# A change to a kernel

A Trainium2 kernel in raw Bass. Each change is traced through the code before it is run; then its result is given, and at the end why.

## The inputs

From the reference program:

~~~python
kernel_name = 'mk_metaformer_d1_conv_nhwc1024_r4_d81d26'
~~~

The reference program's inputs, by name, type and shape:

~~~text
x: float32 [1, 64, 32, 256]
L0_conv_pairs: float32 [1, 32, 32, 32]
L0_conv_ln_m_g: float32 [64]
L0_conv_ln_m_b: float32 [64]
L0_conv_ln_p_g: float32 [32]
L0_conv_ln_p_b: float32 [32]
L0_conv_Wq: float32 [64, 64]
L0_conv_Wk: float32 [64, 64]
L0_conv_Wv: float32 [64, 64]
L0_conv_Wg: float32 [64, 64]
L0_conv_bg: float32 [64]
L0_conv_Wb: float32 [32, 8]
L0_conv_Wo: float32 [64, 64]
L0_conv_bo: float32 [64]
L0_ffn_router_w: float32 [256, 8]
L0_ffn_router_b: float32 [8]
L0_ffn_gate_w: float32 [8, 256, 512]
L0_ffn_gate_b: float32 [8, 512]
L0_ffn_up_w: float32 [8, 256, 512]
L0_ffn_up_b: float32 [8, 512]
L0_ffn_down_w: float32 [8, 512, 256]
L0_ffn_down_b: float32 [8, 256]
~~~

## The kernel

This version passes the check below. Parts that the changes do not touch are left out, as marked.

~~~python
import concourse.bass as bass
from concourse import mybir
from contextlib import ExitStack
D_MODEL = 64
N_SEQ = 32
L_COL = 256
HEADS = 8
D_HEAD = D_MODEL // HEADS
P_DIM = 32
EXPERTS = 8
FF = 512
P = 128
N_HALF = N_SEQ // 2
QUADS = N_HALF // 4
L_HALF = L_COL // 2
GROUP = 4
CHUNK = 16
PAIR = 2 * CHUNK
PAIRS = L_COL // PAIR
TOK = CHUNK * N_SEQ
VCOL = D_HEAD + 1
Q_SCALE = float(D_HEAD) ** -0.5
TOKENS = D_MODEL * N_SEQ
TILES = TOKENS // P
TOP_K = 2
SLOTS = P
BLOCKS = (TOKENS * TOP_K + EXPERTS * (SLOTS - 1)) // SLOTS
BODY = (BLOCKS - 3) // 4
W_EXP = 2 * 2 * FF + (FF // P) * L_COL
W_PIECE = W_EXP // 3
ASSIGN = TILES * TOP_K
PIECES = 4
PIECE = ASSIGN // PIECES
EPS_COL = 1e-6
EPS_TOK = 1e-5
def build(nc, x, pairs, ln_m_g, ln_m_b, ln_p_g, ln_p_b, Wq, Wk, Wv, Wg, bg, Wb, Wo, bo,
          router_w, router_b, gate_w, gate_b, up_w, up_b, down_w, down_b, out):
    fp32, fp16, i32 = mybir.dt.float32, mybir.dt.float16, mybir.dt.int32
    ALU, ACT, AX = mybir.AluOpType, mybir.ActivationFunctionType, mybir.AxisListType
    ctx = ExitStack()
    with ctx:
        def sb(name, shape, dt=fp32):
            return ctx.enter_context(nc.sbuf_tensor(name, shape, dt))
        def sem(name):
            return ctx.enter_context(nc.semaphore(name))
# ... lines 46 to 48 left out
        w_stage = sb("w_stage", [P, 3, W_PIECE])
# ... lines 50 to 52 left out
        e_t = sb("e_t", [P, 2, 2, TOK])
        v_t = sb("v_t", [P, 2, 8 * HEADS * GROUP * VCOL])
        gate = sb("gate", [P, 2, 2 * 4 * D_MODEL])
        g_pre = sb("g_pre", [P, 2 * 4 * D_MODEL])
        att_n = sb("att_n", [P, 4, 2, D_MODEL])
        att_t = sb("att_t", [P, TOK])
        v_flat = v_t[:].rearrange("p a b -> p (a b)")
        proj, att = (v_flat[:, 3072 + TOK * i:3072 + TOK * (i + 1)] for i in range(2))
        q_hi, q_lo, k_hi, k_lo = (z_two[:, i, TOK * k:TOK * (k + 1)] for i in range(2) for k in range(2))
        ident = sb("ident", [P, P])
        ident_h = sb("ident_h", [P, P], fp16)
        ones_h = sb("ones_h", [P, P], fp16)
        w_hi = sb("w_hi", [P, 4 * D_MODEL], fp16)
        w_lo = sb("w_lo", [P, 4 * D_MODEL], fp16)
        bias_t = sb("bias_t", [64, 2 * P], fp16)
        pick = sb("pick", [64, P], fp16)
        head_mask = sb("head_mask", [P, GROUP])
        kb_head = sb("kb_head", [P, GROUP])
        small = sb("small", [P, 218])
        small_i = sb("small_i", [P, 2], i32)
        maxes = sb("maxes", [P, 2, 2 * CHUNK])
        rden = sb("rden", [P, 2, 32])
        wo_half2 = sb("wo_half2", [P, 2, D_MODEL])
        center = gate[:, 1, 0:P]
        before = k_lo[:, 384:512]
        banks = ctx.enter_context(nc.psum_tensor("bank", [P, 8, 512], fp32))
        bank = [banks[:, i, :] for i in range(8)]
# ... lines 80 to 90 left out
        par_flat = spare[1][:, 2048:]
        x_col = [t[:, 1024 * i:1024 * (i + 1)].rearrange("p (n l) -> p n l", n=4)
                 for t, i in ((et_flat, 0), (et_flat, 1), (z_words, 1))]
        x_col = [[t[:, n, :] for n in range(4)] for t in x_col]
        x_col.append([t[:, L_COL * n:L_COL * (n + 1)] for t in (gate[:, 0, :], att_t) for n in range(2)])
        squares = [se_flat[:, 512 * h:512 * (h + 1)] for h in range(2)]
        z_tok = [se_flat[:, 1024 + 512 * h:1024 + 512 * (h + 1)] for h in range(2)]
        z_parts = [z_words.bitcast(fp16)[:, 1024 * h:1024 * (h + 1)].rearrange("p (t s d) -> p t s d", t=8, s=2) for h in range(2)]
        w_raw = par_flat[:, 0:256]
        w_fold = par_flat[:, 256:512]
        pair_g = par_flat[0:32, 512:544]
        pair_b = par_flat[0:32, 544:576]
        wb_sb = par_flat[0:32, 768:776]
        pr = [spare[0][0:32, 1024 * i:1024 * (i + 1)].rearrange("p (i c) -> p i c", c=P_DIM) for i in range(3)]
        pair_s = att_n[0:32].rearrange("p u c v -> p (u c v)")
        bn = g_pre[:, 0:96].rearrange("p (n s) -> p n s", s=6)
        bn2 = g_pre[:, 128:320].rearrange("p (n s) -> p n s", s=12)
        mv = small[:, 0:32].rearrange("p (n s) -> p n s", s=2)
        neg_mean = g_pre[:, 96:112]
        g_col, b_col, bo_col, bg_col, qb_col, kb_col, vb_col, gb_col = (small[:, 144 + i:145 + i] for i in range(8))
        v_tile = [v_t[:, i, :].rearrange("p (t h b c) -> p t h b c", t=8, h=HEADS, b=GROUP) for i in range(2)]
        N_TABLES = 11
        N_CONST, N_PAR, N_CENTER, N_ONES, N_PREP = 10, 18, 5, 2 + 2 * 4, 1 + 1 + 1 + 1 + 2
        var_col, sd_col, rs_col, tmp_col = (small[:, 32 + 16 * i:48 + 16 * i] for i in range(4))
        sum_tok, var_tok, sd_tok = (small[:, 96 + 16 * i:112 + 16 * i] for i in range(3))
        rs_tok, tmp_tok = (small[:, 160 + 16 * i:176 + 16 * i] for i in range(2))
        rw_sb = small[:, 192:208].rearrange("p (c e) -> p c e", c=2)
        rb_row = small[:, 208:216]
        spare_row = small[:, 216:217]
        minus_mean = gate[:, 1, P:2 * P]
        wo_half = g_pre[:, 128:192]
        z_flat = z_stack[:].rearrange("p l n -> p (l n)")
# ... lines 123 to 128 left out
        ws_flat = w_stage[:].rearrange("p k w -> p (k w)")
        def two(flat, at, size, dt=None, parts=None):
            out2 = []
            for i in range(2):
                t = flat[:, at + size * i:at + size * (i + 1)]
                t = t.bitcast(dt) if dt else t
                out2.append(t.rearrange("p (c t) -> p c t", c=parts) if parts else t)
            return out2
# ... lines 137 to 184 left out
        def steps(eng, signal):
            count = [0]
            def step(ins):
                ins.then_inc(signal, 1)
                count[0] += 1
                eng.wait_ge(signal, count[0])
                return count[0]
            return step
        names = """
            const_p const_v z_in0 z_in1 dve_step x_in0 x_in1 x_in2 x_in3 par_in pairs_in pair_par_in r_in
            w_in0 w_in1 w_in2 w_prep ones_ready pair_v pool_pair root_in root_out table_loaded
            stats_ready mean_ready negm_ready xcol_dve xcol_act cen_ready sq_ready
            ztok_ready zhi_ready zlo_ready zlo_last ztr_ready zst0 zst1 zst_last
            pe_prep pe_bias vec_copied bias_copied
            q_ps k_ps v_ps g_ps s_ps av_ps at_ps wo_ps
            q_ready k_ready max_ready sub_ready exp_ready et_ready v_ready
            rden_ready norm_ready gate_ready gate_one gated_ready x1_ready w_hi_done w_hi_pool w_lo_done
            rw_ready rt_ps rt_sb logit_ps lt_ready lt_ps rs_ready xn_act xn_pool rows_out x1_out
            route_p sel_ready route_ps shift_ready prob_ready den_ready wfirst_ready w_ready
            block_ready values_pool place_ready tab_ps tables_ready bias_rows up_rows zero_ready pad_out
            x_got0 x_got1 xt_ps xh_ready xl_ready gu_ps gadd_ready silu_ready uadd_ready
            h_ready ht_ps hh_ready hl_ready y_ps yadd_ready y_ready y_landed0 y_landed1 landed_ready""".split()
        s = {n: sem(n) for n in names}
        token_rows = nc.dram_tensor("token_rows", (TOKENS, L_COL), fp32, kind="Internal").ap()
        block = ctx.enter_context(nc.Block())
        x_view = x[0].rearrange("d (h n) l -> h d n l", h=2)
        @block.sync
        def _(sp):
# ... lines 213 to 216 left out
            for h in range(2):
                rows = slice(64 * h, 64 * h + 64)
                for k, w in enumerate((Wq, Wk, Wv, Wg)):
                    sp.dma_start(w_raw[rows, 64 * k:64 * k + 64], w).then_inc(s["par_in"], 16)
                for col, v in ((g_col, ln_m_g), (b_col, ln_m_b), (bo_col, bo), (bg_col, bg)):
                    sp.dma_start(col[rows, :], v.rearrange("(d a) -> d a", a=1)).then_inc(s["par_in"], 16)
                sp.dma_start(wo_half[rows, :], Wo).then_inc(s["par_in"], 16)
            sp.dma_start(rw_sb, router_w.rearrange("(c p) e -> p c e", p=P)).then_inc(s["r_in"], 16)
            sp.dma_start(rb_row, router_b.partition_broadcast(P)).then_inc(s["r_in"], 16)
            def load_weights(e):
                parts = (gate_w[e].rearrange("(c p) i -> p c i", p=P), up_w[e].rearrange("(c p) i -> p c i", p=P),
                         down_w[e].rearrange("(c p) l -> p c l", p=P))
                for k in range(3):
                    if e >= 1:
                        if k < 2:
                            sp.wait_ge(s["w_hi_done"], 2 * (e - 1) + k + 1)
                        sp.wait_ge(s["w_lo_done"], 3 * (e - 1) + k + 1)
                    c = 2 if k < 2 else 4
                    sp.dma_start(w_stage[:, k, :].rearrange("p (c i) -> p c i", c=c),
                                 parts[k]).then_inc(s[f"w_in{k}"], 16)
            def copy_tokens(j):
                if j >= 4:
                    sp.wait_ge(s["g_ps"], j - 1)
                sp.dma_start(z_pair[j % 2], z_flat[:, PAIR * N_SEQ * j:PAIR * N_SEQ * (j + 1)])\
                    .then_inc(s[f"z_in{j % 2}"], 16)
# ... lines 242 to 252 left out
            for part in range(2):
                sp.wait_ge(s["x1_ready"], 1 + PAIRS // 2 * (part + 1))
                cols = slice(L_HALF * part, L_HALF * (part + 1))
                for h in range(2):
# ... lines 257 to 287 left out
        def _(pool):
            const = steps(pool, s["const_p"])
            def eye(t):
                const(pool.memset(t, 0.0))
                const(pool.affine_select(out=t, in_=t, compare_op=ALU.not_equal, fill=1.0, base=0,
                                         pattern=[[-1, t.shape[1]]], channel_multiplier=1))
            eye(ident[:])
            eye(ident_h[:])
            for h in range(2):
                rows = pick[32 * h:32 * h + 32, :].rearrange("p (u n) -> p u n", u=4)
                const(pool.memset(rows, 0.0))
                const(pool.affine_select(out=rows, in_=rows, compare_op=ALU.not_equal, fill=1.0, base=0,
                                         pattern=[[0, 4], [-1, N_SEQ]], channel_multiplier=1))
            const(pool.memset(wo_half2[:], 0.0))
            const(pool.iota(small_i[:, 0:1], pattern=[[0, 1]], base=0, channel_multiplier=1))
            mean_b = pair_s[:, 0:32].unsqueeze(2).broadcast_to([32, N_SEQ, P_DIM])
            rstd_b = pair_s[:, 64:96].unsqueeze(2).broadcast_to([32, N_SEQ, P_DIM])
            pair = steps(pool, s["pool_pair"])
            pool.wait_ge(s["pair_v"], 1)
            pair(pool.tensor_tensor(pr[0], pr[0], mean_b, ALU.subtract))
            pair(pool.tensor_tensor(pr[1], pr[0], pr[0], ALU.mult))
            prep = steps(pool, s["w_prep"])
            prep(pool.memset(w_lo[64:128, :], 0.0))
            ones = steps(pool, s["ones_ready"])
            for b in range(2):
# ... lines 313 to 321 left out
            def prepare_weights():
                pool.wait_ge(s["par_in"], 16 * N_PAR)
                prep(pool.tensor_scalar(w_fold, w_raw, g_col, None, ALU.mult))
            def split_weights():
                prep(pool.tensor_tensor(w_lo[0:64, :], w_fold[0:64, :], w_hi[0:64, :], ALU.subtract))
                for b in range(2):
                    rows = slice(64 * b, 64 * b + 64)
                    prep(pool.tensor_scalar(wo_half2[rows, b, :], wo_half[rows, :], 0.5, None, ALU.mult))
            for q in range(QUADS):
                for h in range(2 if q < QUADS - 1 else 1):
                    t = 2 * q + h
                    pool.wait_ge(s["zhi_ready"], t + 1)
                    pool.tensor_tensor(z_parts[h][:, :, 1, :], z_tok[h].rearrange("p (t d) -> p t d", t=8),
                                       z_parts[h][:, :, 0, :], ALU.subtract).then_inc(s["zlo_ready"], 1)
                if q == 0:
                    prepare_weights()
                if q == 1:
                    prep(pool.tensor_copy(w_hi[:], w_fold))
                if q == 2:
                    split_weights()
            def gate_plus_one(j):
                pool.wait_ge(s["gate_ready"], j + 1)
                pool.tensor_scalar(gate[:, j % 2, :], gate[:, j % 2, :], 1.0, None, ALU.add).then_inc(s["gate_one"], 1)
            def weights_low(e, pieces):
                for k in pieces:
                    pool.wait_ge(s["w_hi_done"], 2 * e + k + 1)
                    hi = w_exp[:, bass.ds(e * 2 * W_EXP + k * W_PIECE, W_PIECE)]
                    lo = w_exp[:, bass.ds(e * 2 * W_EXP + W_EXP + k * W_PIECE, W_PIECE)]
                    pool.tensor_tensor(lo, w_stage[:, k, :], hi, ALU.subtract).then_inc(s["w_lo_done"], 1)
            def weights_split(e):
                k = 2
                pool.wait_ge(s[f"w_in{k}"], 16 * (e + 1))
                pool.tensor_copy(w_exp[:, bass.ds(e * 2 * W_EXP + k * W_PIECE, W_PIECE)], w_stage[:, k, :])\
                    .then_inc(s["w_hi_pool"], 1)
                pool.wait_ge(s["w_hi_pool"], e + 1)
                hi = w_exp[:, bass.ds(e * 2 * W_EXP + k * W_PIECE, W_PIECE)]
                lo = w_exp[:, bass.ds(e * 2 * W_EXP + W_EXP + k * W_PIECE, W_PIECE)]
                pool.tensor_tensor(lo, w_stage[:, k, :], hi, ALU.subtract).then_inc(s["w_lo_done"], 1)
            def pool_step(j):
                if j == 0:
                    gate_plus_one(0)
                weights_low(j, [0])
                if j + 1 < PAIRS:
                    gate_plus_one(j + 1)
                weights_low(j, [1])
                weights_split(j)
            for j in range(PAIRS):
                pool_step(j)
            pool.wait_ge(s["x1_ready"], 1 + PAIRS)
            n_r = [0]
            def table(ins):
                ins.then_inc(s["route_p"], 1)
                n_r[0] += 1
                pool.wait_ge(s["route_p"], n_r[0])
            table(pool.memset(ws_flat[:, 0:L_COL], 0.0))
# ... lines 377 to 391 left out
            for n in range(TILES - 4, TILES):
                pool.tensor_scalar(xn[:, n, :], x_rows[:, n, :], mv[:, n, 0:1], rs_col[:, n:n + 1],
                                   ALU.subtract, ALU.mult).then_inc(s["xn_pool"], 1)
            pool.wait_ge(s["prob_ready"], 1)
            pool.tensor_scalar(r_den, r_exp, 1.0, None, ALU.add).then_inc(s["den_ready"], 1)
            weight = steps(pool, s["w_ready"])
            pool.wait_ge(s["wfirst_ready"], 1)
# ... lines 399 to 402 left out
            for piece in range(PIECES):
                if piece == PIECES // 2:
                    pool.tensor_tensor(r_values[:, TILES:, 0:BLOCKS], r_block[:, TILES:, :],
                                       tid_f.unsqueeze(2).broadcast_to([P, TILES, BLOCKS]), ALU.mult)                        .then_inc(s["values_pool"], 1)
                cols = slice(PIECE * piece, PIECE * (piece + 1))
                for part, w in ((1, r_wh), (2, r_wl)):
# ... lines 409 to 415 left out
            def gather(b):
                if b >= 2:
                    pool.wait_ge(s["xt_ps"], b - 1)
                pool.indirect_dma_start(xg[b % 2], None, token_rows,
                                        bass.IndirectOffsetOnAxis(t_gather[:, b:b + 1], 0))\
                    .then_inc(s[f"x_got{b % 2}"], 16)
            def scatter(b):
                landed = [pool.value_load(t_landed[i][0:1, b:b + 1], min_val=16, max_val=8 * BLOCKS + 8)
                          for i in range(2)] if b >= 2 else []
                pool.wait_ge(s["y_ready"], b + 1)
                if b == 1:
                    pool.wait_ge(s["y_landed0"], 16)
                for i in range(len(landed)):
                    pool.wait_ge(s[f"y_landed{i}"], landed[i])
                pool.indirect_dma_start(out, bass.IndirectOffsetOnAxis(t_scatter[:, b:b + 1], 0), yw[b % 2], None,
                                        compute_op=ALU.add).then_inc(s[f"y_landed{b % 2}"], 16)
# ... lines 432 to 440 left out
        def _(pe):
            def keep_warm(count, free_bank=bank[7]):
                for _ in range(count):
                    pe.matmul(free_bank[:], ident_h[:], ones_h[:].unsqueeze(1).broadcast_to([P, 4, P]),
                              start=True, stop=True)
            def fold_vectors():
                pe.wait_ge(s["par_in"], 16 * N_PAR)
                for h in range(2):
                    for k in range(4):
                        pe.matmul(bank[7][64 * h:64 * h + 64, k:k + 1], w_raw[0:64, 64 * k:64 * k + 64],
                                  b_col[0:64, :], start=True, stop=True)
                pe.wait_ge(s["r_in"], 32)
                for c in range(2):
                    mm = pe.matmul(bank[7][:, 8:16], minus_mean, rw_sb[:, c, :], start=(c == 0), stop=(c == 1))
                mm.then_inc(s["pe_prep"], 1)
            def pair_bias():
                pe.wait_ge(s["pair_v"], 3)
                out_v = bank[2][0:32, 0:HEADS * N_SEQ].rearrange("p (h i) -> p h i", i=N_SEQ)
                for i in range(N_SEQ):
                    mm = pe.matmul(out_v[:, :, i], pr[2][:, i, :], wb_sb, start=True, stop=True)
                mm.then_inc(s["pe_bias"], 1)
            def centre(q):
# ... lines 463 to 466 left out
                if q == 0:
                    pe.wait_ge(s["const_v"], N_CENTER)
                for h in range(2):
                    if q == 3:
# ... lines 471 to 476 left out
            def stack_tokens(q):
                for h in range(2):
# ... lines 479 to 488 left out
                    mm.then_inc(s["ztr_ready"], 1)
            pe.wait_ge(s["const_p"], N_CONST)
            pe.wait_ge(s["const_v"], N_CENTER)
            centre(0)
            centre(1)
# ... lines 494 to 503 left out
            def tokens_of(j, par):
                return z_flat[:, PAIR * N_SEQ * j:PAIR * N_SEQ * (j + 1)] if isinstance(j, int) else z_pair[par]
            def project(j, z, first=False):
                if first:
                    pe.wait_ge(s["w_prep"], N_PREP)
                    pe.wait_ge(s["zst0"], QUADS)
                    pe.wait_ge(s["zst1"], QUADS - 1)
                    pe.wait_ge(s["zst_last"], 1)
                else:
                    pe.wait_ge(s["v_ready"], GROUP * j)
                    pe.wait_ge(s["gate_ready"], j)
                for k, ready in ((0, "q_ps"), (1, "k_ps")):
                    for w, st in ((w_hi, True), (w_lo, False)):
                        for c in range(2):
                            mm = pe.matmul(bank[4 + k][64 * c:64 * c + 64, :], w[:, 64 * k:64 * k + 64],
                                           z[:, TOK * c:TOK * c + TOK], start=st, stop=not st)
                    mm.then_inc(s[ready], 1)
            def values(j, z):
                pe.wait_ge(s["q_ready"], j + 1)
                for t in range(8):
                    for w, st in ((w_hi, True), (w_lo, False)):
                        mm = pe.matmul(bank[4][:, D_MODEL * t:D_MODEL * t + D_MODEL],
                                       z[:, P * t:P * t + P], w[:, 128:192], start=st, stop=not st)
                mm.then_inc(s["v_ps"], 1)
            def gates(j, z):
                pe.wait_ge(s["k_ready"], GROUP * (j + 1))
                for w, st in ((w_hi, True), (w_lo, False)):
                    for c in range(2):
                        mm = pe.matmul(bank[5][64 * c:64 * c + 64, :], w[:, 192:256],
                                       z[:, TOK * c:TOK * c + TOK]
                                       .rearrange("p (q u n) -> p u q n", q=4, u=4), start=st, stop=not st)
                mm.then_inc(s["g_ps"], 1)
            def scores(j, par, first=False):
                pe.wait_ge(s["k_ready"], GROUP * (j + 1))
                if not first:
# ... lines 539 to 554 left out
                mm.then_inc(s["s_ps"], 1)
            def attend(j, c, par, first=False):
                pe.wait_ge(s["et_ready"], 2 * j + c + 1)
                if c == 0:
                    pe.wait_ge(s["v_ready"], GROUP * (j + 1))
                if not (first and c == 0):
                    pe.wait_ge(s["norm_ready"], 2 * j + c)
                av = bank[6][:, 0:4 * HEADS * VCOL].rearrange("p (u h v) -> p u h v", u=4, h=HEADS)
                for h in range(HEADS):
# ... lines 564 to 568 left out
            def turn_result(j):
                pe.wait_ge(s["norm_ready"], 2 * (j + 1))
                pe.wait_ge(s["x1_ready"], 1 + j)
                for u in range(4):
                    mm = pe.transpose(bank[7][:, P * u:P * u + P], att_n[:, u, :, :].rearrange("p c v -> p (c v)"),
                                      ident[:])
                mm.then_inc(s["at_ps"], 1)
            def project_out(j):
                pe.wait_ge(s["gated_ready"], j + 1)
                turned = att_t[:].rearrange("p (u q h n) -> p h q u n", u=4, q=4, h=2)
                for c in range(2):
                    for h in range(2):
                        mm = pe.matmul(bank[7][64 * h:64 * h + 64, 256 * c:256 * c + 256], wo_half2[:, c, :],
                                       turned[:, h], start=True, stop=True)
                mm.then_inc(s["wo_ps"], 1)
            def pe_step(j, par, first=False):
                z = tokens_of(j + 1, 1 - par)
                if not isinstance(j, int):
# ... lines 587 to 607 left out
            def router_tokens(c, k):
                if c == 1:
                    pe.wait_ge(s["rt_sb"], k + 1)
                for t in range(4):
                    mm = pe.transpose(bank[k][:, P * t:P * t + P], x_rows[:, 4 * k + t, P * c:P * c + P], ident[:])
                mm.then_inc(s["rt_ps"], 1)
            def router_logits(c, k):
                pe.wait_ge(s["rt_sb"], 4 * c + k + 1)
                mm = pe.matmul(bank[4][32 * k:32 * k + 32, :], rw_pad[:, c, :], x_t[c][k], start=(c == 0),
                               stop=(c == 1), skip_group_check=True)
                if c == 1 and k == 3:
                    mm.then_inc(s["logit_ps"], 1)
            turn_result(PAIRS - 2)
            project_out(PAIRS - 2)
            attend(PAIRS - 1, 0, 1)
            pe.wait_ge(s["sub_ready"], 2 * PAIRS)
            router_tokens(0, 0)
            router_tokens(0, 1)
# ... lines 626 to 636 left out
            keep_warm(4, bank[5])
            pe.wait_ge(s["x1_ready"], 1 + PAIRS)
            router_tokens(1, 0)
            router_tokens(1, 1)
# ... lines 641 to 666 left out
            GU = [[bank[0], bank[1]], [bank[2], bank[3]]]
            XT, HT, YB = bank[4], bank[5], bank[6]
            expert_reg = [pe.alloc_register(f"pe_expert{i}") for i in range(2)]
            def load_expert(b, par):
                pe.reg_load(expert_reg[par], t_expert[0:1, bass.ds(b, 1)])
            def weights_of(par):
                return pe.snap(expert_reg[par], min_val=0, max_val=EXPERTS - 1) * (2 * W_EXP)
            def tokens_in(turn, par, first=False):
                b = 2 * turn + par
                pe.wait_ge(s[f"x_got{par}"], 16 * (turn + 1))
                if not first:
                    pe.wait_ge(s["xl_ready"], b)
                for c in range(2):
                    mm = pe.transpose(XT[:, P * c:P * c + P], xg[par][:, P * c:P * c + P], ident[:])
                mm.then_inc(s["xt_ps"], 1)
            def hidden(b, par, k, e, first=False):
                if k == 0:
                    pe.wait_ge(s["xl_ready"], b + 1)
# ... lines 685 to 693 left out
                mm.then_inc(s["gu_ps"], 1)
            def hidden_turned(b, par, first=False):
                pe.wait_ge(s["h_ready"], b + 1)
                if not first:
                    pe.wait_ge(s["hl_ready"], b)
                for c in range(4):
                    mm = pe.transpose(HT[:, P * c:P * c + P], h_sb[par][:, P * c:P * c + P], ident[:])
                mm.then_inc(s["ht_ps"], 1)
            def down(b, par, e, first=False):
                pe.wait_ge(s["hh_ready"], b + 1)
                if not first:
# ... lines 705 to 714 left out
                mm.then_inc(s["y_ps"], 1)
            def pe_block(turn, par, first=False, more=2):
                b = 2 * turn + par
                if more >= 1:
# ... lines 719 to 746 left out
        def _(act):
# ... lines 748 to 751 left out
            def root(k, dst, src):
                act.wait_ge(s["root_in"], k + 1)
                act.activation(dst, src, ACT.Sqrt).then_inc(s["root_out"], 1)
            def stack_out(q, h):
                act.wait_ge(s["ztr_ready"], 2 * q + h + 1)
                act.activation(z_stack_v[:, h, :, :, 4 * q:4 * q + 4],
                               stacked[q][h][:].bitcast(fp16).rearrange("p (i h l) -> p l h i", i=4, h=2),
                               ACT.Copy).then_inc(s[f"zst{h}"], 1)
# ... lines 760 to 766 left out
            def squared(q):
                for h in range(2):
                    act.wait_ge(s["cen_ready"], 2 * q + h + 1)
                    if q >= 1:
                        act.wait_ge(s["root_in"], q + 2)
                    act.activation(squares[h], centred[q][h][:], ACT.Square).then_inc(s["sq_ready"], 1)
# ... lines 773 to 790 left out
            def values_out(j):
                act.wait_ge(s["v_ps"], j + 1)
                if j == 0:
                    act.wait_ge(s["ones_ready"], N_ONES)
                if j >= 2:
                    act.wait_ge(s["av_ps"], 2 * (j - 1))
                for u in range(GROUP):
                    rows = slice(32 * u, 32 * u + 32)
                    act.activation(v_tile[j % 2][rows, :, :, u, 0:D_HEAD],
                                   bank[4][rows, :].rearrange("p (t h c) -> p t h c", t=8, h=HEADS),
                                   ACT.Copy).then_inc(s["v_ready"], 1)
            def gate_tanh(j):
                act.wait_ge(s["g_ps"], j + 1)
                if j >= 2:
                    act.wait_ge(s["gated_ready"], j - 1)
                act.activation(gate[:, j % 2, :], bank[5], ACT.Tanh, bias=gb_col, scale=0.5)\
                    .then_inc(s["gate_ready"], 1)
            def queries_out(j):
                act.wait_ge(s["q_ps"], j + 1)
                if j >= 2:
                    act.wait_ge(s["s_ps"], j - 1)
                act.activation(q_sb[j % 2], bank[4], ACT.Identity, bias=qb_col, scale=Q_SCALE)\
                    .then_inc(s["q_ready"], 1)
            def keys_out(j):
                act.wait_ge(s["k_ps"], j + 1)
                if j >= 1:
                    act.wait_ge(s["s_ps"], j)
                for h in range(GROUP):
                    act.activation(k_exp[:, h, :], bank[5], ACT.Identity, bias=kb_head[:, h:h + 1],
                                   scale=head_mask[:, h:h + 1]).then_inc(s["k_ready"], 1)
            def exps(j, c):
                act.wait_ge(s["sub_ready"], 2 * j + c + 1)
                act.activation(s_exp[:, c, :, :], s_exp[:, c, :, :], ACT.Exp).then_inc(s["exp_ready"], 1)
            def weights_high(e, k):
                act.wait_ge(s[f"w_in{k}"], 16 * (e + 1))
                act.activation(w_exp[:, bass.ds(e * 2 * W_EXP + k * W_PIECE, W_PIECE)], w_stage[:, k, :],
                               ACT.Copy).then_inc(s["w_hi_done"], 1)
            def act_step(j):
                more = j + 1 < PAIRS
                if more:
                    queries_out(j + 1)
                exps(j, 0)
                if more:
                    keys_out(j + 1)
                exps(j, 1)
                weights_high(j, 0)
                if more:
                    values_out(j + 1)
                    gate_tanh(j + 1)
                weights_high(j, 1)
            queries_out(0)
            keys_out(0)
            values_out(0)
            gate_tanh(0)
            for j in range(PAIRS):
                act_step(j)
            def tokens_out(c, k):
                act.wait_ge(s["rt_ps"], 4 * c + k + 1)
                act.activation(x_t[c][k], bank[k][:], ACT.Copy).then_inc(s["rt_sb"], 1)
# ... lines 850 to 853 left out
            def normalised(n):
                act.activation(xn[:, n, :], x_rows[:, n, :], ACT.Identity, bias=neg_mean[:, n:n + 1],
                               scale=rs_col[:, n:n + 1]).then_inc(s["xn_act"], 1)
# ... lines 857 to 869 left out
            act.activation(sd_tok[:, 1:2], sd_tok[:, 0:1], ACT.Silu).then_inc(s["table_loaded"], 1)
            def tokens_high(b, par, first=False):
                act.wait_ge(s["xt_ps"], b + 1)
                if not first:
                    act.wait_ge(s["gu_ps"], 2 * (b - 1))
                act.activation(x_hi[par], bank[4][:, 0:L_COL].rearrange("p (c t) -> p c t", c=2),
                               ACT.Copy).then_inc(s["xh_ready"], 1)
            def silu(b, par, first=False):
                act.wait_ge(s["gadd_ready"], b + 1)
                if not first:
                    act.wait_ge(s["h_ready"], b - 1)
                act.activation(g_silu[par], g_sum[par], ACT.Silu).then_inc(s["silu_ready"], 1)
            def hidden_high(b, par, first=False):
                act.wait_ge(s["ht_ps"], b + 1)
                act.activation(h_hi[par], bank[5][:].rearrange("p (c t) -> p c t", c=4),
                               ACT.Copy).then_inc(s["hh_ready"], 1)
            def weigh(b, par, first=False):
                act.wait_ge(s["yadd_ready"], b + 1)
                if b >= 2:
                    act.wait_ge(s[f"y_landed{b % 2}"], 16 * (b // 2))
                act.activation(yw[par], y_sum[par], ACT.Copy, scale=t_weight[:, bass.ds(b, 1)])\
                    .then_inc(s["y_ready"], 1)
            def act_block(b, par, first=False, more=2):
                hidden_high(b, par, first=first)
                if more >= 1:
                    silu(b + 1, 1 - par, first=first)
                if more >= 2:
                    tokens_high(b + 2, par)
                weigh(b, par, first=first)
# ... lines 899 to 907 left out
        def _(dve):
            step = steps(dve, s["dve_step"])
            n_v = [0]
            def const(ins):
                ins.then_inc(s["const_v"], 1)
                n_v[0] += 1
            def rsqrt(k, y, v, sd, t, ready):
                dve.wait_ge(s["root_out"], k + 1)
                step(dve.reciprocal(y, sd))
                step(dve.tensor_tensor(t, v, y, ALU.mult))
                step(dve.tensor_tensor(t, t, y, ALU.mult))
                step(dve.tensor_scalar(t, t, -0.5, 1.5, ALU.mult, ALU.add))
                last = dve.tensor_tensor(y, y, t, ALU.mult)
                if ready:
                    last.then_inc(ready, 1)
                else:
                    step(last)
# ... lines 925 to 930 left out
            dve.wait_ge(s["const_v"], 4)
            dve.wait_ge(s["const_p"], N_CONST)
            const(dve.tensor_tensor(center, center, ident[:], ALU.add))
            assert n_v[0] == N_CENTER
# ... lines 935 to 939 left out
            step(dve.tensor_reduce(pair_s[:, 0:32], pr[0], AX.X, ALU.add))
            dve.tensor_scalar(pair_s[:, 0:32], pair_s[:, 0:32], 1.0 / P_DIM, None, ALU.mult).then_inc(s["pair_v"], 1)
            def statistics(rows, done):
                for n in rows:
                    dve.bn_stats(bn[:, n, :], x_rows[:, n, :]).then_inc(s["stats_ready"], 1)
                dve.wait_ge(s["stats_ready"], done + len(rows))
                for n in rows:
                    dve.bn_aggr(mv[:, n, :], bn[:, n, :]).then_inc(s["mean_ready"], 1)
# ... lines 948 to 958 left out
            dve.wait_ge(s["mean_ready"], N_HALF)
            dve.tensor_scalar(var_col, mv[:, :, 1], EPS_COL, None, ALU.add).then_inc(s["root_in"], 1)
            dve.wait_ge(s["root_in"], 2)
            rsqrt(1, rs_col, var_col, sd_col, tmp_col, None)
            dve.scalar_tensor_tensor(out=neg_mean, in0=mv[:, :, 0], scalar=-1.0, in1=rs_col, op0=ALU.mult,
                                     op1=ALU.mult).then_inc(s["negm_ready"], 1)
            def columns(q):
                for i in range(4):
                    n = 4 * q + i
                    dve.tensor_scalar(x_col[q][i], x_rows[:, n, :], mv[:, n, 0:1], rs_col[:, n:n + 1],
                                      ALU.subtract, ALU.mult).then_inc(s["xcol_dve"], 1)
            columns(0)
            columns(2)
            columns(3)
            for q in range(QUADS):
# ... lines 974 to 981 left out
                for h in range(2):
                    if q >= 1:
                        dve.wait_ge(s["zlo_ready"], 2 * (q - 1) + h + 1)
                    r = rs_tok[:, 8 * h:8 * h + 8].unsqueeze(2).broadcast_to([P, 8, D_MODEL])
                    dve.tensor_tensor(z_tok[h].rearrange("p (t d) -> p t d", t=8),
                                      centred[q][h][:].rearrange("p (t d) -> p t d", t=8), r,
                                      ALU.mult).then_inc(s["ztok_ready"], 1)
                if q == 0:
                    dve.wait_ge(s["pool_pair"], 5)
                    dve.transpose(pr[2].rearrange("p i c -> p (i c)"), pr[0].rearrange("p i c -> p (i c)"))\
                        .then_inc(s["pair_v"], 1)
                if q == 3:
                    dve.wait_ge(s["pe_prep"], 1)
                    step(dve.tensor_scalar(qb_col, bank[7][:, 0:1], Q_SCALE, None, ALU.mult))
                    step(dve.tensor_copy(kb_col, bank[7][:, 1:2]))
                    step(dve.tensor_scalar(kb_head[:], head_mask[:], kb_col, None, ALU.mult))
                    step(dve.tensor_copy(vb_col, bank[7][:, 2:3]))
                    step(dve.tensor_scalar(gb_col, bank[7][:, 3:4], bg_col, 0.5, ALU.add, ALU.mult))
                    dve.tensor_tensor(rw_sb, rw_sb, bank[7][:, 8:16].unsqueeze(1).broadcast_to([P, 2, EXPERTS]),
                                      ALU.add).then_inc(s["vec_copied"], 1)
                    dve.wait_ge(s["vec_copied"], 1)
            dve.wait_ge(s["zhi_ready"], 2 * QUADS)
            dve.tensor_tensor(z_parts[1][:, :, 1, :], z_tok[1].rearrange("p (t d) -> p t d", t=8),
                              z_parts[1][:, :, 0, :], ALU.subtract).then_inc(s["zlo_last"], 1)
            dve.wait_ge(s["pe_bias"], 1)
            dve.tensor_copy(bias_t[0:32, :], bank[2][0:32, 0:256]).then_inc(s["bias_copied"], 1)
            dve.wait_ge(s["bias_copied"], 1)
            dve.tensor_tensor(bias_t[32:64, :], bank[2][0:32, 0:256], bias_t[0:32, :], ALU.subtract)\
                .then_inc(s["bias_copied"], 1)
            def last_tokens():
                dve.wait_ge(s["ztr_ready"], 2 * QUADS)
                dve.tensor_copy(z_stack_v[:, 1, :, :, 4 * (QUADS - 1):],
                                stacked[QUADS - 1][1][:].bitcast(fp16).rearrange("p (i h l) -> p l h i", i=4, h=2))\
                    .then_inc(s["zst_last"], 1)
            def row_maxes(j, c):
                dve.wait_ge(s["s_ps"], j + 1)
                dve.tensor_reduce(maxes[:, c, :], banks[:, 2 * c:2 * c + 2, :].rearrange("p g (a m) -> p (g a) m", m=N_SEQ),
                                  AX.X, ALU.max).then_inc(s["max_ready"], 1)
            def soften(j, c):
                dve.wait_ge(s["max_ready"], 2 * j + c + 1)
                if j >= 1:
                    dve.wait_ge(s["et_ready"], 2 * (j - 1) + c + 1)
                rows = "p g (a m) -> p (g a) m"
                dve.tensor_tensor(s_exp[:, c, :, :].rearrange(rows, m=N_SEQ),
                                  banks[:, 2 * c:2 * c + 2, :].rearrange(rows, m=N_SEQ),
                                  maxes[:, c, :].unsqueeze(2).broadcast_to([P, 2 * CHUNK, N_SEQ]),
                                  ALU.subtract).then_inc(s["sub_ready"], 1)
            def turn(j, c):
                dve.wait_ge(s["exp_ready"], 2 * j + c + 1)
                if j >= 1:
                    dve.wait_ge(s["av_ps"], 2 * (j - 1) + c + 1)
                dve.transpose(e_t[:, c, :, :].rearrange("p g t -> p (g t)"),
                              s_exp[:, c, :, :].rearrange("p g t -> p (g t)")).then_inc(s["et_ready"], 1)
            def normalise(j, c):
                dve.wait_ge(s["av_ps"], 2 * j + c + 1)
                av = bank[6][:, 0:4 * HEADS * VCOL].rearrange("p (u h v) -> p u h v", u=4, h=HEADS)
                rd = rden[:, c, :].rearrange("p (u h) -> p u h", u=4)
                dve.reciprocal(rd, av[:, :, :, D_HEAD]).then_inc(s["rden_ready"], 1)
                dve.wait_ge(s["rden_ready"], 2 * j + c + 1)
                if j >= 1:
                    dve.wait_ge(s["at_ps"], j)
                dve.tensor_tensor(att_n[:, :, c, :].rearrange("p u (h d) -> p u h d", h=HEADS), av[:, :, :, 0:D_HEAD],
                                  rd.unsqueeze(3).broadcast_to([P, 4, HEADS, D_HEAD]),
                                  ALU.mult).then_inc(s["norm_ready"], 1)
            def apply_gate(j):
                dve.wait_ge(s["at_ps"], j + 1)
                dve.wait_ge(s["gate_one"], j + 1)
                if j >= 1:
                    dve.wait_ge(s["wo_ps"], j)
                dve.scalar_tensor_tensor(out=att_t[:], in0=bank[7], scalar=vb_col, in1=gate[:, j % 2, :],
                                         op0=ALU.add, op1=ALU.mult).then_inc(s["gated_ready"], 1)
            def add_rows(j):
                dve.wait_ge(s["wo_ps"], j + 1)
                dst = x_rows[:, :, PAIR * j:PAIR * (j + 1)]
                dve.scalar_tensor_tensor(out=dst, in0=bank[7].rearrange("p (l n) -> p n l", l=PAIR),
                                         scalar=bo_col, in1=dst, op0=ALU.add, op1=ALU.add).then_inc(s["x1_ready"], 1)
            def dve_step(j):
                if j >= 1:
                    normalise(j - 1, 0)
# ... lines 1061 to 1073 left out
            dve.sem_inc(s["x1_ready"], 1)
# ... lines 1075 to 1081 left out
            head, tail = slice(0, L_COL - 2 * PAIR), slice(L_COL - 2 * PAIR, L_COL)
            dve.wait_ge(s["x1_ready"], 1 + PAIRS - 2)
            for n in range(TILES // 2):
                dve.bn_stats(bn2[:, n, 0:6], x_rows[:, n, head]).then_inc(s["stats_ready"], 1)
# ... lines 1086 to 1088 left out
            add_rows(PAIRS - 1)
            dve.wait_ge(s["x1_ready"], 1 + PAIRS)
            for n in range(TILES):
                dve.bn_stats(bn2[:, n, 6:12], x_rows[:, n, tail]).then_inc(s["stats_ready"], 1)
# ... lines 1093 to 1095 left out
            dve.wait_ge(s["mean_ready"], 2 * TILES)
            dve.tensor_scalar(var_col, mv[:, :, 1], EPS_TOK, None, ALU.add).then_inc(s["root_in"], 1)
            dve.wait_ge(s["root_in"], 7)
            dve.wait_ge(s["route_p"], N_TABLES)
# ... lines 1100 to 1127 left out
            dve.tensor_tensor_scan(r_incl, r_keep, r_sel, 0.0, ALU.mult, ALU.add).then_inc(s["sel_ready"], 1)
            dve.tensor_tensor(r_exp, r_m2, r_m1, ALU.subtract).then_inc(s["shift_ready"], 1)
            dve.wait_ge(s["route_ps"], 1)
            step(dve.tensor_tensor(r_cmp, bank[3][:, 128:136].unsqueeze(2).broadcast_to([P, EXPERTS, TILES]),
# ... lines 1132 to 1181 left out
            for i in range(2):
# ... lines 1183 to 1186 left out
                dve.tensor_scalar(t_landed[i], halves[i], 16.0, 16.0, ALU.mult, ALU.max).then_inc(s["landed_ready"], 1)
            def tokens_low(b, par, first=False):
                dve.wait_ge(s["xh_ready"], b + 1)
                dve.tensor_tensor(x_lo[par], bank[4][:, 0:L_COL].rearrange("p (c t) -> p c t", c=2), x_hi[par],
                                  ALU.subtract).then_inc(s["xl_ready"], 1)
            def expert_of(b):
                return dve.value_load(t_expert[0:1, bass.ds(b, 1)], min_val=0, max_val=EXPERTS - 1)
            def gate_bias(b, par, e, first=False):
                dve.wait_ge(s["gu_ps"], 2 * b + 1)
                if not first:
                    dve.wait_ge(s["silu_ready"], b - 1)
                dve.tensor_tensor(g_sum[par], bank[2 * par][:], gate_b_all[:, bass.ds(e * FF, FF)], ALU.add)\
                    .then_inc(s["gadd_ready"], 1)
            def up_bias(b, par, e, first=False):
                dve.wait_ge(s["gu_ps"], 2 * b + 2)
                dve.tensor_tensor(u_sum[par], bank[2 * par + 1][:], up_b_all[:, bass.ds(e * FF, FF)], ALU.add)\
                    .then_inc(s["uadd_ready"], 1)
            def gated(b, par, first=False):
                dve.wait_ge(s["silu_ready"], b + 1)
                dve.wait_ge(s["uadd_ready"], b + 1)
                if not first:
                    dve.wait_ge(s["ht_ps"], b - 1)
                dve.tensor_tensor(h_sb[par], g_silu[par], u_sum[par], ALU.mult).then_inc(s["h_ready"], 1)
            def hidden_low(b, par):
                dve.wait_ge(s["hh_ready"], b + 1)
                dve.tensor_tensor(h_lo[par], bank[5][:].rearrange("p (c t) -> p c t", c=4), h_hi[par],
                                  ALU.subtract).then_inc(s["hl_ready"], 1)
            def down_bias(b, par, e, first=False):
                dve.wait_ge(s["y_ps"], b + 1)
                dve.tensor_tensor(y_sum[par], bank[6][:, 0:L_COL], down_b_all[:, bass.ds(e * L_COL, L_COL)], ALU.add)\
                    .then_inc(s["yadd_ready"], 1)
            def dve_block(b, par, first=False, more=2):
                if more >= 1:
                    e1 = expert_of(b + 1)
                    gate_bias(b + 1, 1 - par, e1, first=first)
                hidden_low(b, par)
                if more >= 1:
                    up_bias(b + 1, 1 - par, e1)
                if more >= 2:
                    tokens_low(b + 2, par)
                if more >= 1:
                    gated(b + 1, 1 - par, first=first)
                down_bias(b, par, expert_of(b), first=first)
# ... lines 1230 to 1243 left out
_INS = ['x', 'L0_conv_pairs', 'L0_conv_ln_m_g', 'L0_conv_ln_m_b', 'L0_conv_ln_p_g', 'L0_conv_ln_p_b', 'L0_conv_Wq',
# ... lines 1245 to 1247 left out
def kernel(**inputs):
# ... lines 1249 to 1254 left out
    for name in _INS:
        a = _np.ascontiguousarray(inputs[name])
        arrays[f"in_{name}_dram"] = a
        args.append(nc.dram_tensor(f"in_{name}_dram", a.shape, _mybir.dt.from_np(a.dtype), kind="ExternalInput").ap())
    args.append(nc.dram_tensor("out_dram", (TOKENS + SLOTS, L_COL), _mybir.dt.float32, kind="ExternalOutput").ap())
# ... lines 1260 to 1263 left out
~~~

## The check

Each version is built for the chip and then run in the instruction-level simulator with its race detector on. The run must end, and the outputs must be finite and agree with the reference within bounds. A version can fail by a data race, a semaphore race, a deadlock, NaN or inf, wrong values, a read of memory that it has not written, or a refusal by the build. The simulator fills memory that was never written with NaN and refuses most reads of bytes that still belong to an earlier tile.

## Change 1, to the kernel above

~~~diff
--- before.py
+++ after.py
@@ -62,6 +62,8 @@
         ident = sb("ident", [P, P])
         ident_h = sb("ident_h", [P, P], fp16)
         ones_h = sb("ones_h", [P, P], fp16)
+        sum_32 = sb("sum_32", [64, P], fp16)
+        v_bias = sb("v_bias", [64, D_MODEL], fp16)
         w_hi = sb("w_hi", [P, 4 * D_MODEL], fp16)
         w_lo = sb("w_lo", [P, 4 * D_MODEL], fp16)
         bias_t = sb("bias_t", [64, 2 * P], fp16)
@@ -100,6 +102,7 @@
         w_fold = par_flat[:, 256:512]
         pair_g = par_flat[0:32, 512:544]
         pair_b = par_flat[0:32, 544:576]
+        b_wide = par_flat[0:64, 576:704]
         wb_sb = par_flat[0:32, 768:776]
         pr = [spare[0][0:32, 1024 * i:1024 * (i + 1)].rearrange("p (i c) -> p i c", c=P_DIM) for i in range(3)]
         pair_s = att_n[0:32].rearrange("p u c v -> p (u c v)")
@@ -110,7 +113,7 @@
         g_col, b_col, bo_col, bg_col, qb_col, kb_col, vb_col, gb_col = (small[:, 144 + i:145 + i] for i in range(8))
         v_tile = [v_t[:, i, :].rearrange("p (t h b c) -> p t h b c", t=8, h=HEADS, b=GROUP) for i in range(2)]
         N_TABLES = 11
-        N_CONST, N_PAR, N_CENTER, N_ONES, N_PREP = 10, 18, 5, 2 + 2 * 4, 1 + 1 + 1 + 1 + 2
+        N_CONST, N_PAR, N_CENTER, N_ONES, N_PREP = 11, 18, 5, 2 + 2 * 4, 1 + 1 + 1 + 1 + 2
         var_col, sd_col, rs_col, tmp_col = (small[:, 32 + 16 * i:48 + 16 * i] for i in range(4))
         sum_tok, var_tok, sd_tok = (small[:, 96 + 16 * i:112 + 16 * i] for i in range(3))
         rs_tok, tmp_tok = (small[:, 160 + 16 * i:176 + 16 * i] for i in range(2))
@@ -198,7 +201,7 @@
             pe_prep pe_bias vec_copied bias_copied
             q_ps k_ps v_ps g_ps s_ps av_ps at_ps wo_ps
             q_ready k_ready max_ready sub_ready exp_ready et_ready v_ready
-            rden_ready norm_ready gate_ready gate_one gated_ready x1_ready w_hi_done w_hi_pool w_lo_done
+            wide_ready rden_ready norm_ready gate_ready gated_ready x1_ready w_hi_done w_hi_pool w_lo_done
             rw_ready rt_ps rt_sb logit_ps lt_ready lt_ps rs_ready xn_act xn_pool rows_out x1_out
             route_p sel_ready route_ps shift_ready prob_ready den_ready wfirst_ready w_ready
             block_ready values_pool place_ready tab_ps tables_ready bias_rows up_rows zero_ready pad_out
@@ -228,8 +231,8 @@
                          down_w[e].rearrange("(c p) l -> p c l", p=P))
                 for k in range(3):
                     if e >= 1:
-                        if k < 2:
-                            sp.wait_ge(s["w_hi_done"], 2 * (e - 1) + k + 1)
+                        if k < 1:
+                            sp.wait_ge(s["w_hi_done"], e)
                         sp.wait_ge(s["w_lo_done"], 3 * (e - 1) + k + 1)
                     c = 2 if k < 2 else 4
                     sp.dma_start(w_stage[:, k, :].rearrange("p (c i) -> p c i", c=c),
@@ -299,6 +302,7 @@
                 const(pool.affine_select(out=rows, in_=rows, compare_op=ALU.not_equal, fill=1.0, base=0,
                                          pattern=[[0, 4], [-1, N_SEQ]], channel_multiplier=1))
             const(pool.memset(wo_half2[:], 0.0))
+            const(pool.memset(sum_32[:], 1.0 / 32))
             const(pool.iota(small_i[:, 0:1], pattern=[[0, 1]], base=0, channel_multiplier=1))
             mean_b = pair_s[:, 0:32].unsqueeze(2).broadcast_to([32, N_SEQ, P_DIM])
             rstd_b = pair_s[:, 64:96].unsqueeze(2).broadcast_to([32, N_SEQ, P_DIM])
@@ -339,32 +343,24 @@
                     prep(pool.tensor_copy(w_hi[:], w_fold))
                 if q == 2:
                     split_weights()
-            def gate_plus_one(j):
-                pool.wait_ge(s["gate_ready"], j + 1)
-                pool.tensor_scalar(gate[:, j % 2, :], gate[:, j % 2, :], 1.0, None, ALU.add).then_inc(s["gate_one"], 1)
-            def weights_low(e, pieces):
-                for k in pieces:
-                    pool.wait_ge(s["w_hi_done"], 2 * e + k + 1)
+            def weights_low(e):
+                for k in (0,):
+                    pool.wait_ge(s["w_hi_done"], e + 1)
                     hi = w_exp[:, bass.ds(e * 2 * W_EXP + k * W_PIECE, W_PIECE)]
                     lo = w_exp[:, bass.ds(e * 2 * W_EXP + W_EXP + k * W_PIECE, W_PIECE)]
                     pool.tensor_tensor(lo, w_stage[:, k, :], hi, ALU.subtract).then_inc(s["w_lo_done"], 1)
-            def weights_split(e):
-                k = 2
+            def weights_split(e, k):
                 pool.wait_ge(s[f"w_in{k}"], 16 * (e + 1))
                 pool.tensor_copy(w_exp[:, bass.ds(e * 2 * W_EXP + k * W_PIECE, W_PIECE)], w_stage[:, k, :])\
                     .then_inc(s["w_hi_pool"], 1)
-                pool.wait_ge(s["w_hi_pool"], e + 1)
+                pool.wait_ge(s["w_hi_pool"], 2 * e + k)
                 hi = w_exp[:, bass.ds(e * 2 * W_EXP + k * W_PIECE, W_PIECE)]
                 lo = w_exp[:, bass.ds(e * 2 * W_EXP + W_EXP + k * W_PIECE, W_PIECE)]
                 pool.tensor_tensor(lo, w_stage[:, k, :], hi, ALU.subtract).then_inc(s["w_lo_done"], 1)
             def pool_step(j):
-                if j == 0:
-                    gate_plus_one(0)
-                weights_low(j, [0])
-                if j + 1 < PAIRS:
-                    gate_plus_one(j + 1)
-                weights_low(j, [1])
-                weights_split(j)
+                weights_split(j, 1)
+                weights_low(j)
+                weights_split(j, 2)
             for j in range(PAIRS):
                 pool_step(j)
             pool.wait_ge(s["x1_ready"], 1 + PAIRS)
@@ -449,6 +445,8 @@
                     for k in range(4):
                         pe.matmul(bank[7][64 * h:64 * h + 64, k:k + 1], w_raw[0:64, 64 * k:64 * k + 64],
                                   b_col[0:64, :], start=True, stop=True)
+                pe.wait_ge(s["wide_ready"], 1)
+                pe.matmul(bank[7][:, 128:192], b_wide, w_raw[0:64, 128:192], start=True, stop=True)
                 pe.wait_ge(s["r_in"], 32)
                 for c in range(2):
                     mm = pe.matmul(bank[7][:, 8:16], minus_mean, rw_sb[:, c, :], start=(c == 0), stop=(c == 1))
@@ -520,10 +518,13 @@
                     mm.then_inc(s[ready], 1)
             def values(j, z):
                 pe.wait_ge(s["q_ready"], j + 1)
+                pe.matmul(bank[4], sum_32[:], v_bias[:].unsqueeze(1).broadcast_to([64, 8, D_MODEL]),
+                          start=True, stop=False, skip_group_check=True)
                 for t in range(8):
-                    for w, st in ((w_hi, True), (w_lo, False)):
+                    for w in (w_hi, w_lo):
                         mm = pe.matmul(bank[4][:, D_MODEL * t:D_MODEL * t + D_MODEL],
-                                       z[:, P * t:P * t + P], w[:, 128:192], start=st, stop=not st)
+                                       z[:, P * t:P * t + P], w[:, 128:192], start=False, stop=(w is w_lo),
+                                       skip_group_check=True)
                 mm.then_inc(s["v_ps"], 1)
             def gates(j, z):
                 pe.wait_ge(s["k_ready"], GROUP * (j + 1))
@@ -837,7 +838,6 @@
                 if more:
                     values_out(j + 1)
                     gate_tanh(j + 1)
-                weights_high(j, 1)
             queries_out(0)
             keys_out(0)
             values_out(0)
@@ -990,12 +990,15 @@
                     dve.wait_ge(s["pool_pair"], 5)
                     dve.transpose(pr[2].rearrange("p i c -> p (i c)"), pr[0].rearrange("p i c -> p (i c)"))\
                         .then_inc(s["pair_v"], 1)
+                    dve.wait_ge(s["par_in"], 16 * N_PAR)
+                    dve.tensor_copy(b_wide, b_col[0:64, :].broadcast_to([64, P])).then_inc(s["wide_ready"], 1)
                 if q == 3:
                     dve.wait_ge(s["pe_prep"], 1)
                     step(dve.tensor_scalar(qb_col, bank[7][:, 0:1], Q_SCALE, None, ALU.mult))
                     step(dve.tensor_copy(kb_col, bank[7][:, 1:2]))
                     step(dve.tensor_scalar(kb_head[:], head_mask[:], kb_col, None, ALU.mult))
-                    step(dve.tensor_copy(vb_col, bank[7][:, 2:3]))
+                    step(dve.tensor_copy(v_bias[0:32, :], bank[7][0:32, 128:192]))
+                    step(dve.tensor_tensor(v_bias[32:64, :], bank[7][0:32, 128:192], v_bias[0:32, :], ALU.subtract))
                     step(dve.tensor_scalar(gb_col, bank[7][:, 3:4], bg_col, 0.5, ALU.add, ALU.mult))
                     dve.tensor_tensor(rw_sb, rw_sb, bank[7][:, 8:16].unsqueeze(1).broadcast_to([P, 2, EXPERTS]),
                                       ALU.add).then_inc(s["vec_copied"], 1)
@@ -1045,10 +1048,10 @@
                                   ALU.mult).then_inc(s["norm_ready"], 1)
             def apply_gate(j):
                 dve.wait_ge(s["at_ps"], j + 1)
-                dve.wait_ge(s["gate_one"], j + 1)
+                dve.wait_ge(s["gate_ready"], j + 1)
                 if j >= 1:
                     dve.wait_ge(s["wo_ps"], j)
-                dve.scalar_tensor_tensor(out=att_t[:], in0=bank[7], scalar=vb_col, in1=gate[:, j % 2, :],
+                dve.scalar_tensor_tensor(out=att_t[:], in0=gate[:, j % 2, :], scalar=1.0, in1=bank[7],
                                          op0=ALU.add, op1=ALU.mult).then_inc(s["gated_ready"], 1)
             def add_rows(j):
                 dve.wait_ge(s["wo_ps"], j + 1)
~~~

### Trace

1. The diff, hunk by hunk.
 - New SBUF tiles `sum_32` [64,128] fp16 and `v_bias` [64,64] fp16.
 - `b_wide` = `par_flat[0:64, 576:704]`, between `pair_b` (544:576) and `wb_sb` (768:776).
 - `N_CONST` goes 10 to 11, with a Pool memset of `sum_32`.
 - Semaphore `wide_ready` is added, `gate_one` dropped.
 - `load_weights`: only k=0 waits on `w_hi_done`, for e; the `w_lo_done` wait is unchanged.
 - Pool: `gate_plus_one` goes; piece 1 is now split on Pool; the step order is piece 1, piece 0, piece 2.
 - PE: one matmul into `bank[7][:, 128:192]`; `values` opens bank 4 with a bias matmul and accumulates.
 - ACT: `weights_high(j, 1)` is removed.
 - DVE: writes `b_wide` and `v_bias` instead of `vb_col`; `apply_gate` changes operands and its wait.

2. Constants. Two `eye` calls give 4, two `pick` halves give 4 (8), `wo_half2` 9, `sum_32` 10, iota 11. `N_CONST` = 11 agrees. Growth per partition is 256 + 128 bytes, too small to sum against a total that cannot be formed.

3. Who writes `b_wide` before PE reads it? At q == 0 DVE waits `par_in` ≥ 288; the sync queue issues 2·(4+4+1) = 18 such loads, so `b_col` has landed. The copy increments `wide_ready`, and PE does `pe.wait_ge(s["wide_ready"], 1)`. Can this be circular? DVE at q == 0 needs its own tile's centring, which PE issues in `centre(0)` at the start, plus `pool_pair` work, whose printed part depends on DVE. The call of `fold_vectors` is left out, but `centre(0)` and `centre(1)` precede the omitted calls. The backing of `spare` is left out too; within the printed views columns 576:704 are free. No cycle shows.

4. The bias matmul: `b_wide` [64,128] stationary, `w_raw[0:64, 128:192]` moving, output [128,64], each row holding Wvᵀb. It starts and stops alone. The next group in bank 7, columns 8:16, clears bits but not data, as the Trainium skill's PSUM page states, so columns 128:192 survive until DVE reads them behind `pe_prep` ≥ 1, which comes from a later PE matmul.

5. `v_bias`: rows 0:32 hold the fp16 rounding, rows 32:64 the remainder. The subtraction has one PSUM and one SBUF input, within the one-PSUM-input limit. Both writes are wrapped in `step`, so DVE waits for each. PE first reads `v_bias` in `values(0)`, after `project(first)` has waited `zst_last` ≥ 1, which DVE increments later in its program. This access is ordered.

6. Does the accumulation in bank 4 hold? The opener covers 8·64 = 512 columns and 128 partitions with `start=True`, so every bit in the bank is set. The 16 following matmuls use `start=False` and add. The opener adds 32·hi/32 + 32·lo/32, the bias, to every token. The previous content is guarded by `q_ready` ≥ j+1. Since softmax weights sum to one after division, a bias on v equals the old `vb_col` on the result; `(gate + 1) * bank[7]` then matches the old product.

7. The gate. `apply_gate(j)` waits `gate_ready` ≥ j+1, incremented by the tanh itself. The overwrite, `gate_tanh(j)` for j ≥ 2, waits `gated_ready` ≥ j-1, which is the reader of step j-2. Two buffers, closed. `vb_col` has no remaining printed reader.

8. Pool's split counts. For e=0, k=1: after the copy `w_hi_pool` is 1, the wait is 2·0+1 = 1. For k=2: 2 and 2. For e=7, k=2: 16 and 16. Closed. ACT now increments `w_hi_done` once per expert, and `weights_low(e)` waits e+1; those agree.

9. Who frees each piece of `w_stage` for the next load? The order of `w_lo_done` increments used to be k = 0, 1, 2, and the loader waits `3 * (e - 1) + k + 1`. `pool_step` now runs `weights_split(j, 1)`, `weights_low(j)`, `weights_split(j, 2)`, so the order is piece 1, piece 0, piece 2.
 - e=1, k=0: the wait is `w_lo_done` ≥ 1. The value 1 now means the subtraction of piece 1 is done. Piece 0's subtraction raises it to 2.
 - e=1, k=1: the wait is ≥ 2, reached after pieces 1 and 0, so safe.
 - e=1, k=2: ≥ 3, all three, safe.

10. Does the other wait close k=0? `sp.wait_ge(s["w_hi_done"], e)` with e=1 means ACT has copied piece 0 into `w_exp`. That same value 1 is what releases Pool's `weights_low(0)`: `pool.wait_ge(s["w_hi_done"], 1)`. Then Pool runs `pool.tensor_tensor(lo, w_stage[:, 0, :], hi, ALU.subtract)` while the sync queue may already issue the DMA of expert 1 into `w_stage[:, 0, :]`. Both are released by the same two facts: `w_hi_done` = 1 and Pool's piece 1 done.

11. Could something else order them? The Pool signals in this loop are `w_hi_pool` and `w_lo_done`; gate signals from Pool are gone. A sync wait before `load_weights(1)` on PE progress, such as `g_ps` in `copy_tokens`, says nothing about Pool's subtraction. The calls of `load_weights` are left out (242 to 252), but the function's own protection is these two waits. For e=4: `w_lo_done` ≥ 10 is met after piece 1 of expert 3, while piece 0 of expert 3 needs 11. For e=7: ≥ 19 against 20 needed. Every reload of piece 0 lacks the order.

12. Is the overlap real in bytes? The DMA writes 1024 fp32 words per partition of `w_stage[:, 0, :]`; the subtraction reads the same words. The SBUF page of the Trainium skill puts DMA and engine accesses on separate ports, so nothing in hardware makes one wait for the other. Were the DMA early, expert e-1's low part would come from the wrong weights.

13. Remaining places. For Pool's memset of `ws_flat` after the loop, ACT's last read of piece 0 is covered by `w_hi_done` ≥ 8; piece 1 is no longer read by ACT. Any other waits on `w_hi_done` in omitted lines cannot be judged.

14. Weighing: numerics, the new PSUM group and the gate close by printed lines. The reordering of `w_lo_done` leaves the reload of piece 0 unordered with Pool's read of it, already at expert 1. The forecast is a data race on `w_stage[:, 0, :]`, visible to the race detector before values are compared.

Verdict before the run: it fails with a data race (chance of passing: 5 in 100).

### Result

The version failed with a data race.

~~~text
RaceCondition: Single-core race (core 0)
WRITE(w_stage) without proper synchronization with prior op READ(w_stage) which is Pool instruction #47, but this WRITE is only synchronized with Pool instructions through #46. The current op is SDMA packets on HWDGE queue of SP (qSPDynamicHW) engines 0,1,2,3,4,5,6,7,8,9,10,11,12,13,14,15 (#33 on engine 0).
Prior Instruction I-269 :  PL TensorTensor wait:S[w_hi_done]>=1 out=[dt.float16@w_exp_set+3072:[[49152, 128], [1, 1024]]] in=[dt.float32@w_stage_set:[[3072, 128], [1, 1024]], dt.float16@w_exp_set:[[49152, 128], [1, 1024]]] op=AluOpType.subtract  update:S[w_lo_done]++1
Current Instruction I-90 :  SP DMACopy wait:S[w_lo_done]>=1 out=[dt.float32@w_stage_set:[[3072, 128], [512, 2], [1, 512]]] in=[dt.float32@in_L0_ffn_gate_w_dram_set+131072:[[512, 128], [65536, 2], [1, 512]]] queue=qSPDynamicHW mode=Copy oob_is_err=True cce_op=AluOpType.bypass single_packet=False ant_dge_precooked=True  update:S[w_in0]+=16
~~~

## Trying a fix

Steps 9 to 11 found it: Pool instruction #47, I-269, reads piece 0 behind `w_hi_done` >= 1, while I-90 reloads it behind `w_lo_done` >= 1, which piece 1 already supplies. The loader must count piece 0's increment, the second of each expert, so k = 0 waits for 3 * (e - 1) + 2.

~~~diff
--- before.py
+++ after.py
@@ -234,5 +234,5 @@
                         if k < 1:
                             sp.wait_ge(s["w_hi_done"], e)
-                        sp.wait_ge(s["w_lo_done"], 3 * (e - 1) + k + 1)
+                        sp.wait_ge(s["w_lo_done"], 3 * (e - 1) + max(2, k + 1))
                     c = 2 if k < 2 else 4
                     sp.dma_start(w_stage[:, k, :].rearrange("p (c i) -> p c i", c=c),
~~~

The waits become 2, 2 and 3 for expert 1 and 20, 20 and 21 for expert 7, so each covers its own piece in the order 1, 0, 2. No new cycle should arise, because k = 1 already waited for that count before any later sync work, and piece 0's subtraction needs no later load. No space is added. The remaining risk is a left-out wait on `w_hi_done`, or a left-out use of `spare` or bank 7. Chance of passing: 86 in 100.

The patched version passed the check.

The pass confirms that counts 2, 2 and 3 order the reloads in the simulator, though the patched version was not run on a chip. The patch cures the fault and keeps Pool's new piece order and the rest of the change. It gives up only the unsafe early load of piece 0: the k = 1 wait already needed count 2. The `w_hi_done` wait is now implied by the stronger one. The forecast's doubts about left-out lines did not come true; the printed code shows no other place to mend.

## Why change 1 failed

The rule comes from the code and the message: where a wait on a shared counter is all that orders a reload after a read, its count must be one that is reached only once that read is done. Before the change Pool subtracted the pieces in the order 0, 1, 2, so the wait for k + 1 named the right piece. On a chip the failing code leaves the same overlap open, and the Trainium skill gives DMA and engines separate SBUF ports, so the low part could be formed from the next expert's weights (not run).

The trace in hindsight. The forecast of a data race was right, and steps 9 to 11 decided it. Recounted: for e=4 the wait is 3·3+1 = 10 and piece 0's subtraction is the 11th; for e=7, 19 against 20; the split waits 1, 2 and 16 hold; `N_CONST` is 11; 18 loads give 288. Steps 3 and 11 leaned on left-out lines, the backing of `spare` and the calls of `load_weights`; the message shows the load carrying the printed `w_lo_done` wait, and the race shows that no left-out wait orders it. The pass of the patched version, which keeps the bias matmul, `b_wide` and the new gate, settles those doubts for the simulator.

To carry over. When a change reorders work that increments one shared counter, recheck each wait that reads a count as a particular piece, and ask whether its other wait releases the reader rather than follows it.
